# A change to a kernel

A Trainium2 kernel in raw Bass for eight cores. Each change is traced through the code before it is run; then its result is given, and at the end why.

## The inputs

The reference program's inputs, by name, type and shape, before any split over the cores:

~~~text
x: float32 [32, 64, 256]
ctx_2048: float32 [32, 64, 256]
itok_BxS_0_1023: int32 [32, 64]
g_xattn: float32 [4]
g_ffn: float32 [4]
L0_xattn_ln_w: float32 [256]
L0_xattn_ln_b: float32 [256]
L0_xattn_wq: float32 [2048, 256]
L0_xattn_wq_scale: float32 []
L0_xattn_q_in_scale: float32 [256]
L0_xattn_wqx: float32 [2048, 256]
L0_xattn_wqx_scale: float32 []
L0_xattn_qx_in_scale: float32 [256]
L0_xattn_wk: float32 [1024, 256]
L0_xattn_wk_scale: float32 []
L0_xattn_k_in_scale: float32 [256]
L0_xattn_wv: float32 [1024, 256]
L0_xattn_wv_scale: float32 []
L0_xattn_v_in_scale: float32 [256]
L0_xattn_w_kv_x: float32 [2048, 256]
L0_xattn_qln_w: float32 [128]
L0_xattn_qln_b: float32 [128]
L0_xattn_kln_w: float32 [128]
L0_xattn_kln_b: float32 [128]
L0_xattn_qxln_w: float32 [128]
L0_xattn_qxln_b: float32 [128]
L0_xattn_kxln_w: float32 [128]
L0_xattn_kxln_b: float32 [128]
L0_xattn_wproj: float32 [256, 4096]
L0_xattn_proj_w_scale: float32 []
L0_xattn_proj_in_scale: float32 []
L0_xattn_proj_smooth: float32 [4096]
L0_ffn_gate_w: float32 [32, 256]
L0_ffn_wg: float32 [32, 256, 176]
L0_ffn_wu: float32 [32, 256, 176]
L0_ffn_wd: float32 [32, 176, 256]
L0_ffn_swg: float32 [256, 352]
L0_ffn_swu: float32 [256, 352]
L0_ffn_swd: float32 [352, 256]
L1_xattn_q_w: float32 [256, 256]
L1_xattn_q_b: float32 [256]
L1_xattn_k_w: float32 [256, 256]
L1_xattn_k_b: float32 [256]
L1_xattn_v_w: float32 [256, 256]
L1_xattn_v_b: float32 [256]
L1_xattn_k_img_w: float32 [256, 256]
L1_xattn_k_img_b: float32 [256]
L1_xattn_v_img_w: float32 [256, 256]
L1_xattn_v_img_b: float32 [256]
L1_xattn_o_w: float32 [256, 256]
L1_xattn_o_b: float32 [256]
L1_xattn_norm_q_w: float32 [256]
L1_xattn_norm_k_w: float32 [256]
L1_xattn_norm_k_img_w: float32 [256]
L1_ffn_W_up: float32 [1024, 256]
L1_ffn_W_gate: float32 [1024, 256]
L1_ffn_W_down: float32 [256, 1024]
L2_xattn_Wq: float32 [256, 256]
L2_xattn_bq: float32 [256]
L2_xattn_Wkv: float32 [256, 512]
L2_xattn_bkv: float32 [512]
L2_xattn_Wp: float32 [256, 256]
L2_xattn_bp: float32 [256]
L2_ffn_gate_w: float32 [1024, 256]
L2_ffn_gate_b: float32 [1024]
L2_ffn_val_w: float32 [1024, 256]
L2_ffn_val_b: float32 [1024]
L2_ffn_out_w: float32 [256, 1024]
L2_ffn_out_b: float32 [256]
L3_xattn_W_kvc: float32 [256, 64]
L3_xattn_W_dq: float32 [256, 96]
L3_xattn_W_uq: float32 [96, 2048]
L3_xattn_W_qr: float32 [96, 1024]
L3_xattn_W_uk: float32 [64, 2048]
L3_xattn_W_kr: float32 [64, 64]
L3_xattn_W_uv: float32 [64, 2048]
L3_xattn_W_o: float32 [2048, 256]
L3_ffn_w_gate: float32 [1024, 256]
L3_ffn_w_up: float32 [1024, 256]
L3_ffn_w_down: float32 [256, 1024]
~~~

## The kernel

This version passes the check below. Parts that the changes do not touch are left out, as marked.

~~~python
import numpy as np
from contextlib import ExitStack
import concourse.bass as bass
from concourse import mybir
F32 = mybir.dt.float32
# ... lines 6 to 11 stand in the diff
AX = mybir.AxisListType
P = 128
CORES = 8
B_ALL, S, D = 32, 64, 256
B = B_ALL // CORES
T = B * S
NT = T // P
T_KEYS = B_ALL * S
NT_KEYS = T_KEYS // P
KD = D // P
BPT = P // S
# ... lines 23 to 34 left out
    def sb(self, name, shape, dt=F32):
        return self.ctx.enter_context(self.nc.sbuf_tensor(f"{self.name}_{name}", shape, dt))
    def ps(self, name, shape, dt=F32):
        return self.ctx.enter_context(self.nc.psum_tensor(f"{self.name}_{name}", shape, dt))
    def sem(self, name):
        s = self.sem_ctx.enter_context(self.nc.semaphore(f"{self.name}_{name}"))
        self.sems.append(s)
        return s
# ... lines 43 to 52 left out
class Steps:
    def __init__(self, eng, sem, first=0):
        self.eng, self.sem, self.first, self.count = eng, sem, first, 0
    def __call__(self, ins):
        self.count += 1
        ins.then_inc(self.sem, 1)
        self.eng.wait_ge(self.sem, self.first + self.count)
def tile_cols(n, size=P):
    return slice(n * size, (n + 1) * size)
SMALL = (("ln_w", KD), ("ln_b", KD), ("s_in", 4 * KD), ("w_s", 4), ("smooth", 32), ("proj", 2), ("head_ln", 8), ("gates", 8), ("l1x_gain", 2 * KD))
def small_columns(name):
    names = [n for n, _ in SMALL]
    first = sum(width for _, width in SMALL[:names.index(name)])
    return slice(first, first + SMALL[names.index(name)][1])
# ... lines 67 to 74 left out
ROPE = 64
def rope_table():
    half = ROPE // 2
# ... lines 78 to 115 left out
def in_turn(steps, order, units):
    furthest, nearest = (f(ahead for _, ahead, *_ in order) for f in (max, min))
    for m in range(-furthest, units - nearest):
        for name, ahead, *part in order:
            if 0 <= m + ahead < units:
                steps[name](m + ahead, *part)
L0_TENSOR_ORDER = (("turn_normal", 1), ("project", 2, 1), ("turn_probs", 0), ("score", 1), ("mix", 0), ("out", -1), ("project", 3, 0))
L0_SCALAR_ORDER = (("turned", 1), ("copy_probs", 0), ("normals", 2, 0), ("exp", 1), ("normals", 2, 1), ("scale_out", 0))
L0_VECTOR_ORDER = (("count", 2, 0), ("quantise", -1), ("shifts", 2, 0), ("count", 2, 1), ("soft", 1), ("shifts", 2, 1), ("norm_probs", 1))
def l0_xattn(nc, a, env):
    HD = P
    NG, BLOCKS = a["l0_w"].shape[0], a["l0_w"].shape[3]
    HP = (BLOCKS - 4) // 2
    SCALE = float(1.0 / np.sqrt(HD))
    X, HT, CT, ident = env.X, env.HT, env.CT, env.ident
    NORMS = HP + 1
    UNITS = NG * NT
# ... lines 133 to 135 left out
    with ExitStack() as hold:
        sb = lambda name, shape, dt=F32: hold.enter_context(nc.sbuf_tensor(f"l0x_{name}", shape, dt))
# ... lines 138 to 148 left out
        with Stage(nc, "l0x") as st:
            first, second = RowNorm(st, "first"), RowNorm(st, "second")
# ... lines 151 to 164 left out
            top, total, tinv = (st.sb(s, [P, 2 * BPT]) for s in ("top", "total", "tinv"))
# ... lines 166 to 172 left out
            ps_o = ps[:, 5:5 + BPT, 2 * P:2 * P + 2 * HP * S].rearrange("p b (c s) -> p b c s", s=S)
            ps_y = ps[:, 7, :].rearrange("p (n d) -> p n d", d=D)
            ps_h = ps[:, 7, :].rearrange("p (k n t) -> p k n t", k=KD, n=NT)
            names = ("ab_made", "counted", "aggregated", "prob_step", "var_made", "rstd_made", "shift_made", "normal_made", "n_turned", "qk_copied",
                     "scores_made", "soft_step", "exp_made", "probs_made", "p_turned", "p_copied", "o_made", "o_scaled", "y_step", "cat_made", "y_made", "added")
# ... lines 178 to 181 left out
            with st.block() as block:
                @block.sync
                def _(sp):
# ... lines 185 to 191 left out
                    sp.dma_start(CT[:, :, T:T_KEYS], ctxT[:, :, T:T_KEYS]).then_inc(rest_loaded, 16)
# ... lines 193 to 197 left out
                def _(pool):
# ... lines 199 to 207 left out
                    first.power(nc, env, pool)
                    second.power(nc, env, pool)
                    for m in range(UNITS):
# ... lines 211 to 214 left out
                def _(pe):
# ... lines 216 to 254 left out
                    def mix(m):
                        pe.wait_ge(g("p_copied"), m + 1)
                        for att in range(2):
                            for b in range(BPT):
                                rows = slice(b * S, (b + 1) * S)
                                ins = mm(ps_o[:, b, att * HP:(att + 1) * HP, :], value[rows, m % VALUES, att, :], pT[rows, att, :], start=True, stop=True)
                        ins.then_inc(g("o_made"), 1)
                    def out(m):
                        grp, n = divmod(m, NT)
                        pe.wait_ge(g("cat_made"), m + 1)
                        for c in range(2 * HP):
                            ins = mm(ps_y[:, n, :], cat[:, m % DEPTH, c, :], p_buf[:, grp % RING, c, :], start=(m == 0 and c == 0),
                                     stop=(m == UNITS - 1 and c == 2 * HP - 1))
# ... lines 268 to 274 left out
                    in_turn({"project": project, "turn_normal": turn_normal, "score": score, "turn_probs": turn_probs, "mix": mix, "out": out}, L0_TENSOR_ORDER, UNITS)
                @block.scalar
                def _(act):
                    def normals(m, att):
                        act.wait_ge(g("shift_made"), 2 * m + att + 1)
                        if att == 0 and m >= DEPTH:
                            act.wait_ge(g("n_turned"), m - DEPTH + 1)
                        for c in range(NORMS):
                            j = att * NORMS + c
                            ins = nc.scalar.activation(normal[:, m % DEPTH, j, :], ps_ab[:, att, c, :], ACT.Identity, scale=rstd[:, j:j + 1], bias=shift[:, j:j + 1])
                        if att == 0 and m >= VALUES:
                            act.wait_ge(g("o_made"), m - VALUES + 1)
                        ins = nc.scalar.copy(value[:, m % VALUES, att, :], ps_ab[:, att, HP + 1, :])
                        ins.then_inc(g("normal_made"), 1)
                    def turned(m):
                        act.wait_ge(g("n_turned"), m + 1)
                        act.wait_ge(g("scores_made"), m)
                        for att in range(2):
                            w = ln[:, 2 * att, :]
                            nc.scalar.activation(qT[:, att], ps_n[:, 3 * att:3 * att + HP, :].rearrange("p h (b s) -> p b h s", b=BPT), ACT.Identity,
                                                 scale=w[:, 0:1], bias=w[:, 1:2])
                            w = ln[:, 2 * att + 1, :]
                            ins = nc.scalar.activation(kT[:, att, :], ps_n[:, 3 * att + HP, :], ACT.Identity, scale=w[:, 0:1], bias=w[:, 1:2])
                        ins.then_inc(g("qk_copied"), 1)
                    def exp(m):
                        act.wait_ge(g("soft_step"), 2 * m + 2)
                        nc.scalar.activation(scores[:], scores[:], ACT.Exp, scale=SCALE).then_inc(g("exp_made"), 1)
# ... lines 302 to 304 left out
                    def scale_out(m):
                        act.wait_ge(g("o_made"), m + 1)
                        act.wait_ge(g("cat_made"), m)
                        for c in range(2 * HP):
                            ins = nc.scalar.activation(y[:, c, :].rearrange("p (b s) -> p b s", s=S), ps_o[:, :, c, :], ACT.Copy,
                                                       scale=inv_smooth[:, c // HP, m // NT, c % HP:c % HP + 1])
# ... lines 311 to 321 left out
                    for k in range(KD):
                        nc.scalar.activation(HT[:, k, :], ps_h[:, k].rearrange("p n t -> p (n t)"), ACT.Identity,
                                             scale=ln_w[:, k:k + 1], bias=ln_b[:, k:k + 1]).then_inc(HT_made, 1)
                    act.wait_ge(HT_made, KD)
                    act.wait_ge(scales_made, 1)
                    def scale_in(j):
                        for k in range(KD):
                            nc.scalar.activation(x_in[:, j, k, :], HT[:, k, :], ACT.Copy, scale=inv[:, j, k:k + 1]).then_inc(x_scaled, 1)
                    scale_in(0)
                    for j in range(len(LIN)):
# ... lines 332 to 334 left out
                        for k in range(KD):
                            nc.scalar.activation(xs[:, j, k, :], x_in[:, j, k, :], ACT.Copy, scale=s_out[:, j, k:k + 1]).then_inc(xs_made, 1)
                    in_turn({"normals": normals, "turned": turned, "exp": exp, "copy_probs": copy_probs, "scale_out": scale_out}, L0_SCALAR_ORDER, UNITS)
                @block.vector
                def _(dve):
# ... lines 340 to 350 left out
                    def shifts(m, att):
# ... lines 352 to 354 left out
                        nc.vector.scalar_tensor_tensor(out=shift[:, of(att)], in0=mv[:, of(att), 0], scalar=-1.0, in1=rstd[:, of(att)],
                                                       op0=ALU.mult, op1=ALU.mult).then_inc(g("shift_made"), 1)
# ... lines 357 to 362 left out
                    def norm_probs(m):
                        dve.wait_ge(g("exp_made"), m + 1)
                        link = Steps(dve, g("prob_step"), 2 * m)
                        flat = lambda v: v.rearrange("p a b t -> p (a b) t")
                        link(nc.vector.tensor_reduce(total[:], flat(scores[:]), AX.X, ALU.add))
                        link(nc.vector.reciprocal(tinv[:], total[:]))
# ... lines 369 to 379 left out
                    first.count(nc, dve, X)
                    for n in range(NT):
                        first.apply(nc, dve, h[:, n, :], X, n).then_inc(h_made, 1)
# ... lines 383 to 398 left out
                    in_turn({"count": count, "shifts": shifts, "soft": soft, "norm_probs": norm_probs, "quantise": quantise}, L0_VECTOR_ORDER, UNITS)
                    dve.wait_ge(g("y_made"), UNITS)
# ... lines 401 to 411 left out
def mx_limits(nc, link, low, hi, lo, largest):
    link(nc.vector.tensor_scalar(low, low, 0.25, 2.0 ** -126, ALU.mult, ALU.max))
    nc.vector.tensor_scalar(hi, low, largest, None, ALU.mult)
    nc.vector.tensor_scalar(lo, low, -largest, None, ALU.mult)
def mx_round(nc, link, x, work, shared, limits, out, fraction, largest):
# ... lines 417 to 422 left out
    mx_limits(nc, link, low, hi, lo, largest)
    link(nc.vector.tensor_tensor(split(work), split(work), wide(low), ALU.max))
    link(nc.vector.scalar_tensor_tensor(out=x, in0=work, scalar=c, in1=x, op0=ALU.mult, op1=ALU.add))
    link(nc.vector.scalar_tensor_tensor(out=out, in0=work, scalar=-c, in1=x, op0=ALU.mult, op1=ALU.add))
# ... lines 427 to 432 left out
LEAST = 1e-8
V_CHUNK = 512
V_CHUNKS = KD * T_KEYS // V_CHUNK
MX_WIDE = 1024
SUM_PIECES = 8
# ... lines 438 to 444 left out
TURNS = sorted([(first + 7 + half, "v", 2 * o + half) for o, first in enumerate(ROUND_VALUES_AT) for half in range(2)]
# ... lines 446 to 448 left out
class Ahead:
    def __init__(self, nc, a, env, sb):
        self.nc, self.a, self.env = nc, a, env
        self.w_v, self.w_k, self.k_bias, self.v_bias = sb("w_v", [P, KD, D]), sb("w_k", [P, KD, D]), sb("k_bias", [P, D]), sb("v_bias", [P, KD])
        self.stage = sb("stage", [P, 4, T_KEYS])
        self.rounded, self.mx = sb("rounded", [P, T_KEYS], BF16), sb("mx", [P, MX_WIDE], BF16)
# ... lines 455 to 458 left out
        self.junk = sb("junk", [P, SUM_PIECES, T_KEYS // SUM_PIECES], BF16)
        self.shifts = sb("shifts", [P, 2])
        self.sums, self.inv = sb("w_sums", [P, SUM_PIECES, 6]), sb("w_inv", [P, 6])
        names = ("v_loaded", "k_loaded", "cleared", "l1f_loaded", "l2f_loaded0", "l2f_loaded1", "l2f_loaded2", "mx_loaded0", "mx_loaded1", "mx_loaded2", "summed", "totalled", "gamma_step",
                 "scaled", "ternary0", "ternary1", "ternary2", "ternary3", "ternary4", "ternary5", "whole", "v_made", "v_copied", "v_step", "v_shifted", "v_clipped", "v_rounded",
                 "k_made", "k_read", "k_step", "parts_made", "mx_step", "mx_made", "turned", "copied")
        self.sem = {name: env.sem(f"ahead_{name}") for name in names}
# ... lines 466 to 472 left out
    def load(self, sp):
        a, g, env = self.a, self.sem, self.env
        H = a["l1f_downT"].shape[0]
        for j, w in enumerate(("up", "gate")):
            sp.dma_start(env.l1f_up[:, :, j * H:(j + 1) * H], a[f"l1f_{w}T"].rearrange("(k p) h -> p k h", p=P)).then_inc(g["l1f_loaded"], 16)
# ... lines 478 to 489 left out
    def sync(self, sp, b):
# ... lines 491 to 494 left out
        for j, at in enumerate(L2F_LOADS_AT):
            if b == at:
                if j < 2:
                    sp.wait_ge(g["v_rounded"], 2 * (j + 1))
                else:
                    sp.wait_ge(g["whole"], 8)
# ... lines 501 to 534 left out
    TOTALS = ((0, 3), (3, 5), (5, 6))
    def total(self, pe, i):
        first, last = self.TOTALS[i]
        pe.wait_ge(self.sem["summed"], 2 * last)
# ... lines 539 to 543 left out
    def turn(self, pe, kind, i):
# ... lines 545 to 557 left out
        ins.then_inc(g["turned"], 1)
# ... lines 559 to 567 left out
        for o, first in enumerate(ROUND_VALUES_AT):
# ... lines 569 to 579 left out
    def shift_values(self, act, o, half):
# ... lines 581 to 584 left out
        self.nc.scalar.activation(v, v, ACT.Identity, scale=self.v_inv[:, o:o + 1], bias=self.shifts[:, 0:1]).then_inc(self.sem["v_shifted"], 1)
    def whole_values(self, act, o, half):
        act.wait_ge(self.sem["v_clipped"], o + 1)
        if o > 0:
            act.wait_ge(self.sem["turned"], TURN["v", 1] + 1)
# ... lines 590 to 592 left out
        env, j = self.env, i
# ... lines 594 to 600 left out
    def round_ternary(self, act, j, step, half):
# ... lines 602 to 605 left out
        if step == 0:
            act.wait_ge(g["scaled"], 1 + (j >= 3) + (j == 5))
            self.nc.scalar.activation(w, w, ACT.Copy, scale=self.inv[:, j:j + 1]).then_inc(g[f"ternary{j}"], 1)
# ... lines 609 to 612 left out
        else:
            act.wait_ge(g[f"ternary{j}"], half + 3)
            self.nc.scalar.activation(out, w, ACT.Sign, bias=self.shifts[:, 1:2]).then_inc(g["whole"], 1)
    def magnitude(self, act, j, step):
# ... lines 617 to 619 left out
        each, width = SUM_PIECES // w.shape[1], w.shape[1] * w.shape[2] // SUM_PIECES
        act.wait_ge(g["summed"], 2 * j + step)
# ... lines 622 to 624 left out
        ins.then_inc(g["summed"], 1)
    def copy(self, act, kind, i):
        env = self.env
        act.wait_ge(self.sem["turned"], TURN[kind, i] + 1)
# ... lines 629 to 641 left out
        for o, first in enumerate(ROUND_VALUES_AT):
# ... lines 643 to 652 left out
    def scale(self, dve, i):
        g, env = self.sem, self.env
        first, last = self.TOTALS[i]
# ... lines 656 to 659 left out
        add, floor = (1e-8, 0.0) if i == 0 else (0.0, 1e-5)
        link = Steps(dve, g["gamma_step"], 2 * i)
        link(self.nc.vector.tensor_scalar(gamma, self.ps[:, 1, 0:last - first], 1.0 / count, add, ALU.mult, ALU.add))
        link(self.nc.vector.tensor_scalar(gamma, gamma, floor, None, ALU.max))
        self.nc.vector.reciprocal(self.inv[:, first:last], gamma).then_inc(g["scaled"], 1)
    def round_values(self, dve, o, part):
        g, ts = self.sem, self.nc.vector.tensor_scalar
        s, i = self.env.v_scale[:, o:o + 1], self.v_inv[:, o:o + 1]
        link = Steps(dve, g["v_step"], 5 * o + min(part, 2))
        if part < 2:
            dve.wait_ge(g["v_copied"], (o + 1) * T_KEYS // V_CHUNK)
# ... lines 671 to 680 left out
    def round_keys(self, dve, u, part):
        g, nc = self.sem, self.nc
        tt, ts = nc.vector.tensor_tensor, nc.vector.tensor_scalar
        link = Steps(dve, g["k_step"], sum(self.K_LINKS) * u + sum(self.K_LINKS[:part]))
# ... lines 685 to 701 left out
        elif part == 2:
# ... lines 703 to 705 left out
            else:
                dve.wait_ge(g["turned"], TURN["k", NT * u - 1] + 1)
# ... lines 708 to 714 left out
    def round_mx(self, dve, i, part):
# ... lines 716 to 720 left out
        link = Steps(dve, g["mx_step"], sum(self.MX_LINKS) * i + sum(self.MX_LINKS[:part]))
# ... lines 722 to 735 left out
        else:
            if i > 0:
                dve.wait_ge(g["turned"], TURN["mx", i - 1] + 1)
            nc.vector.tensor_tensor(split(self.mx[:]), split(x), least, ALU.max).then_inc(g["mx_made"], 1)
def l0_ffn(nc, a, env):
    E = a["l0f_gateT"].shape[1]
    TOTAL = a["l0f_down"].shape[0]
    ROUTED = TOTAL - a["L0_ffn_swd"].shape[0]
    TOP = 6
    GROUP = 2
# ... lines 746 to 750 left out
    PARTS, SLOT = 3, E
    rows = [min(P, TOTAL - b * P) for b in range(NB)]
    X, HT, ident, identb = env.X, env.HT, env.ident, env.identb
    with ExitStack() as hold:
        sb = lambda name, shape, dt=F32: hold.enter_context(nc.sbuf_tensor(f"l0f_{name}", shape, dt))
# ... lines 756 to 759 left out
        def load_weights(sp, i):
            first, last = i * GROUP * P, min((i + 1) * GROUP * P, TOTAL)
            sp.dma_start(up[:, i % RING, :, 0:last - first], a["l0f_up"][:, :, first:last]).then_inc(loaded[i % RING], 16)
            full = (last - first) // P
            if full:
                sp.dma_start(down[:, i % RING, 0:full, :], a["l0f_down"][first:first + full * P, :].rearrange("(r p) d -> p r d", p=P)).then_inc(loaded[i % RING], 16)
            if first + full * P < last:
                sp.dma_start(down[0:last - first - full * P, i % RING, full, :], a["l0f_down"][first + full * P:last, :]).then_inc(loaded[i % RING], 16)
# ... lines 768 to 770 left out
        with Stage(nc, "l0f_route") as st:
# ... lines 772 to 777 left out
            top, total, inv, more = (st.sb(s, [P, NT]) for s in ("top", "total", "inv", "more"))
# ... lines 779 to 781 left out
            gate_loaded, h_made, x_turned, x_copied, l_made, step, exp_made, found, one_made, parts_made, turned, copied = (st.sem(s) for s in names)
            wide = lambda v: v.unsqueeze(2).to_broadcast([P, NT, E])
            with st.block() as block:
# ... lines 785 to 796 left out
                def _(pe):
# ... lines 798 to 817 left out
                    ins.then_inc(turned, 1)
                @block.scalar
                def _(act):
# ... lines 821 to 827 left out
                    nc.scalar.activation(p[:], p[:], ACT.Exp).then_inc(exp_made, 1)
                    for i in LOTS[2]:
                        ahead.copy_values(act, ps_values, i)
                    act.wait_ge(turned, 1)
# ... lines 832 to 834 left out
                def _(dve):
# ... lines 836 to 842 left out
                    dve.wait_ge(exp_made, 1)
# ... lines 844 to 868 left out
            half, hid = (st.sb(s, [P, DEPTH, T]) for s in ("half", "hid"))
# ... lines 870 to 938 left out
def l1_xattn(nc, a, env):
    NH = 16
    HD = D // NH
# ... lines 942 to 944 left out
    X, ident, CT = env.X, env.ident, env.CT
    c_twice = env.c_twice = env.ctx.enter_context(nc.sbuf_tensor("c_twice", [P, KD, NT * BPT, 2, S], F32))
    with Stage(nc, "l1x") as st:
# ... lines 948 to 960 left out
        top, total, inv = (st.sb(s, [P, NT, NH]) for s in ("top", "total", "inv"))
        probsT, o, oT, y = st.sb("probsT", [P, NT, NH // 2, P]), st.sb("o", [P, NT, D]), st.sb("oT", [P, NT, KD, P]), st.sb("y", [P, NT, D])
        ps_first, ps_t, ps_o = st.ps("ps_first", [P, 2, 512]), st.ps("ps_t", [P, 2 * KD, P]), st.ps("ps_o", [P, NT, D])
# ... lines 964 to 968 left out
        names = ("k_loaded", "q_loaded", "v_loaded", "o_loaded", "bias_loaded", "zeroed", "masked", "xh_made", "x_turned", "x_copied", "c_copied",
                 "qk_made", "v_made", "step", "power_made", "root_made", "qk_normed", "qk_turned", "qk_copied", "keys_made", "value_step", "values_made",
                 "scores_made", "soft_step", "norm_step", "exp_made", "probs_made", "p_turned", "p_copied", "o_made", "o_copied", "o_turned", "oT_copied",
# ... lines 972 to 975 left out
        Q, K, V, O = range(4)
        with st.block() as block:
            @block.sync
            def _(sp):
                for j, w, loaded in ((K, "k_img", "k_loaded"), (Q, "q", "q_loaded"), (V, "v_img", "v_loaded")):
                    sp.dma_start(wT[:, j], a[f"l1x_{w}T"].rearrange("(k p) o -> p k o", p=P)).then_inc(g(loaded), 16)
                for j, w in ((Q, "q"), (K, "k_img"), (V, "v_img"), (O, "o")):
# ... lines 983 to 985 left out
            def _(pool):
# ... lines 987 to 992 left out
                nc.gpsimd.affine_select(out=head_mask[:], in_=head_mask[:], compare_op=ALU.is_ge, fill=0.0, base=0,
                                        pattern=[[-HD, HH]], channel_multiplier=1).then_inc(g("masked"), 1)
                pool.wait_ge(g("masked"), 3)
                nc.gpsimd.affine_select(out=head_mask[:], in_=head_mask[:], compare_op=ALU.is_ge, fill=0.0, base=HD - 1,
                                        pattern=[[HD, HH]], channel_multiplier=-1).then_inc(g("masked"), 1)
# ... lines 998 to 1004 left out
            def _(pe):
# ... lines 1006 to 1010 left out
                def project_values(n):
                    for b in range(BPT):
                        for k in range(KD):
                            ins = mm(ps_v[n][:, b, :], c_twice[:, k, n * BPT + b].rearrange("p h s -> p (h s)"), wT[:, V, k, :], start=(k == 0), stop=(k == KD - 1))
# ... lines 1015 to 1038 left out
                def mix(n):
# ... lines 1040 to 1043 left out
                    for j in range(NH // 2):
                        for b in range(BPT):
                            ins = mm(ps_o[b * S:(b + 1) * S, n, j * 2 * HD:(j + 1) * 2 * HD], probsT[:, n, j, b * S:(b + 1) * S],
                                     values[:, n, b, j * 2 * HD:(j + 1) * 2 * HD], start=True, stop=True)
                    ins.then_inc(g("o_made"), 1)
# ... lines 1049 to 1092 left out
            def _(act):
                def copy_qk(n):
                    act.wait_ge(g("qk_turned"), n + 1)
                    for j in range(2):
                        for k in range(KD):
                            ins = nc.scalar.activation(qkT[:, n, j, k, :], ps_t[:, j * KD + k, :], ACT.Copy, scale=gain[:, j, k:k + 1])
                    ins.then_inc(g("qk_copied"), 1)
                def exp(n):
                    act.wait_ge(g("soft_step"), 2 * n + 2)
                    nc.scalar.activation(scores[:, n], scores[:, n], ACT.Exp, scale=float(SCALE)).then_inc(g("exp_made"), 1)
# ... lines 1103 to 1105 left out
                def copy_mix(n):
                    act.wait_ge(g("o_made"), n + 1)
                    nc.scalar.copy(o[:, n, :], ps_o[:, n, :]).then_inc(g("o_copied"), 1)
# ... lines 1109 to 1126 left out
            def _(dve):
# ... lines 1128 to 1136 left out
                def spread_values(n):
# ... lines 1138 to 1140 left out
                    for b in range(BPT):
                        v = values[:, n, b, :].rearrange("p (j c) -> p j c", c=2 * HD)
                        ins = tt(v, v, pair_mask[:].rearrange("p h c -> p (h c)").unsqueeze(1).to_broadcast([P, NH // 2, 2 * HD]), ALU.mult)
                    ins.then_inc(g("values_made"), 1)
                def scale(n):
# ... lines 1146 to 1161 left out
                def norm_probs(n):
                    link = Steps(dve, g("norm_step"), 2 * n)
                    dve.wait_ge(g("exp_made"), n + 1)
                    link(nc.vector.tensor_reduce(total[:, n, :], scores[:, n], AX.X, ALU.add))
                    link(nc.vector.reciprocal(inv[:, n, :], total[:, n, :]))
# ... lines 1167 to 1179 left out
                for n in range(NT):
                    scale(n)
# ... lines 1182 to 1204 left out
    X, identb = env.X, env.identb
# ... lines 1206 to 1335 left out
class LowRank:
    LOADS = 7
    def __init__(self, nc, a, env):
        self.nc, self.a = nc, a
        self.ctx = env.ctx.enter_context(ExitStack())
        sb = lambda name, shape, dt=F32: self.ctx.enter_context(nc.sbuf_tensor(f"l3x_{name}", shape, dt))
        self.QC, self.KVC, self.HD, self.NH = a["L3_xattn_W_dq"].shape[1], a["L3_xattn_W_kvc"].shape[1], 128, a["l3x_uq"].shape[1]
# ... lines 1343 to 1346 left out
        raw = lambda name, width: self.ctx.enter_context(nc.sbuf_tensor(f"l3x_{name}", [self.HD, self.NH, width], F32))
# ... lines 1348 to 1379 left out
def l1_ffn(nc, a, env):
    H = a["l1f_downT"].shape[0]
    HK = H // P
    X, ident = env.X, env.ident
    upT, downT, gamma = env.l1f_up, env.l1f_down, env.l1f_gamma
    low = env.low_rank = LowRank(nc, a, env)
    with Stage(nc, "l1f") as st:
# ... lines 1387 to 1395 left out
        with st.block() as block:
# ... lines 1397 to 1403 left out
            def _(pe):
# ... lines 1405 to 1415 left out
                for b in range(HK):
                    for first, ps, read, done in ((0, ps_up, silu_made, up_made), (H, ps_gate, hidden_made, gate_made)):
                        if b >= DEPTH:
                            pe.wait_ge(read, b - DEPTH + 1)
                        for k in range(KD):
                            ins = nc.tensor.matmul(ps[:, b % DEPTH, 0:T], upT[:, k, first + b * P:first + (b + 1) * P], xT[:, k, :], start=(k == 0), stop=(k == KD - 1))
# ... lines 1422 to 1426 left out
            def _(act):
                act.wait_ge(x_turned, 1)
                nc.scalar.copy(xT[:].rearrange("p k (n t) -> p n k t", t=P), ps_x[:]).then_inc(x_copied, 1)
                for b in range(HK):
# ... lines 1431 to 1433 left out
                    nc.scalar.activation(act_up[:, b % DEPTH, :], ps_up[:, b % DEPTH, 0:T], ACT.Silu, scale=gamma[:, 0:1]).then_inc(silu_made, 1)
            @block.vector
            def _(dve):
# ... lines 1437 to 1440 left out
                for b in range(HK):
                    dve.wait_ge(silu_made, b + 1)
                    dve.wait_ge(gate_made, b + 1)
                    if b >= DEPTH:
                        dve.wait_ge(down_made, b - DEPTH + 1)
                    nc.vector.scalar_tensor_tensor(out=hidden[:, b % DEPTH, :], in0=ps_gate[:, b % DEPTH, 0:T], scalar=gamma[:, 1:2], in1=act_up[:, b % DEPTH, :],
                                                   op0=ALU.mult, op1=ALU.mult).then_inc(hidden_made, 1)
                dve.wait_ge(scale_made, 1)
                dve.wait_ge(down_made, HK)
# ... lines 1450 to 1457 stand in the diff
    for m in range(units):
        at = m * (T_KEYS // L2_BANK) % L2_BANKS
        long_first = at == L2_BANKS - 2
        widths = (2, 1, 1) if long_first else (1, 2, 1)
        firsts = (0, 2, 3) if long_first else (2, 0, 3)
        for k, (width, first) in enumerate(zip(widths, firsts)):
            banks = [(at + b) % L2_BANKS for b in range(width)]
            assert banks == list(range(banks[0], banks[0] + width))
            all_pieces.append((first * L2_BANK, width * L2_BANK, banks[0], max(last[b] for b in banks)))
            for b in banks:
                last[b] = L2_PIECES * m + k + 1
            at += width
    return all_pieces
def l2_xattn(nc, a, env):
    NH, HD, PARTS = L2_HEADS, L2_HEAD, L2_PARTS
    ROWS = PARTS * HD
    QSCALE = float(1.0 / np.sqrt(HD))
    X, ident, identb = env.X, env.ident, env.identb
    with ExitStack() as hold:
        sb = lambda name, shape, dt=F32: hold.enter_context(nc.sbuf_tensor(f"l2x_{name}", shape, dt))
        PAIR, BASE = 2, L2_BASE
        NB2 = NH // PAIR
        QT, KT, V, v_scale = sb("QT", [P, NB2, T], BF16), env.KT, env.V, env.v_scale
        q_scale, minus_q_scale = sb("q_scale", [P, NT, NH]), sb("minus_q_scale", [P, NT, NH])
        w_p = sb("w_p", [P, KD, D])
        p_bias = sb("p_bias", [P, D])
        with Stage(nc, "l2x_queries") as st:
# ... lines 1485 to 1487 left out
            qk, scale, inv = st.sb("qk", [P, NT, D]), st.sb("scale", [P, NT, NH]), st.sb("inv", [P, NT, NH])
            parts_wide = st.sb("parts", [P, NT, NH, BASE], BF16)
            parts = parts_wide[:, :, :, 0:ROWS].rearrange("p n h (a d) -> p (n h) a d", d=HD)
# ... lines 1491 to 1494 left out
            names = ("cleared", "loaded", "xh_made", "x_turned", "x_copied", "projected", "step", "parts_made", "turned", "copied")
            cleared, loaded, xh_made, x_turned, x_copied, projected, step, parts_made, turned, copied = (st.sem(s) for s in names)
            with st.block() as block:
# ... lines 1498 to 1509 left out
                def _(pe):
# ... lines 1511 to 1524 left out
                    for t in range(NT):
                        for j in range(NB2):
                            ins = nc.tensor.transpose(ps_t[:, t, j, :], parts_wide[:, t, PAIR * j:PAIR * (j + 1), :].rearrange("p h r -> p (h r)"), identb[:])
                        ins.then_inc(turned, 1)
                @block.scalar
                def _(act):
# ... lines 1531 to 1535 left out
                    for t in range(NT):
                        act.wait_ge(turned, t + 1)
                        nc.scalar.copy(QT[:, :, t * P:(t + 1) * P], ps_t[:, t]).then_inc(copied, 1)
                @block.vector
                def _(dve):
                    tt, ts = nc.vector.tensor_tensor, nc.vector.tensor_scalar
                    link = Steps(dve, step)
                    heads = qk[:].rearrange("p n (h d) -> p (n h) d", d=HD)
                    flat = lambda v: v[:].rearrange("p n h -> p (n h)")
                    wide = lambda v: flat(v).unsqueeze(2).to_broadcast([P, NT * NH, HD])
# ... lines 1546 to 1551 left out
                    link(nc.vector.tensor_reduce(flat(scale), heads, AX.X, ALU.max, apply_absolute_value=True))
                    link(ts(scale[:], scale[:], 1.0 / 127.0, LEAST, ALU.mult, ALU.max))
                    link(nc.vector.reciprocal(inv[:], scale[:]))
# ... lines 1555 to 1557 left out
                    link(nc.vector.tensor_copy(q_scale[:], scale[:]))
                    link(ts(minus_q_scale[:], scale[:], -1.0, None, ALU.mult))
                    dve.wait_ge(cleared, 1)
                    for part in range(PARTS):
                        link(nc.vector.tensor_copy(parts[:, :, part, :], heads))
                    dve.sem_inc(parts_made, 1)
        out = sb("out", [P, NT, D])
        with Stage(nc, "l2x") as st:
            WIDE, TURNS_OUT = T_KEYS // 2, L2_LAG + 1
            HT8 = NT_KEYS // 2
# ... lines 1568 to 1580 stand in the diff
            read_by = lambda m, j: L2_PIECES * (m + 1) if j else L2_PIECES * m + (1 if pieces[L2_PIECES * m][1] == WIDE else 2)
            larger_found = st.sem("larger_found")
            with st.block() as block:
                @block.sync
                def _(sp):
                    for m in range(UNITS):
                        p = m % TURNS_OUT
# ... lines 1588 to 1594 stand in the diff
                    nc.gpsimd.memset(ln255[:], LN255).then_inc(constant_made, 1)
                @block.tensor
                def _(pe):
                    def score(m, k):
                        h, n = divmod(m, NT)
                        rows = slice(h % PAIR * BASE, (h % PAIR + 1) * BASE)
                        first, width, bank, free_after = pieces[L2_PIECES * m + k]
                        if free_after > 0:
                            pe.wait_ge(exp_made, free_after)
                        for c in range(0, width, L2_BANK):
                            ins = nc.tensor.matmul(bank_of(bank, width)[:, c:c + L2_BANK], QT[rows, h // PAIR, n * P:(n + 1) * P],
                                                   KT[rows, h // PAIR, first + c:first + c + L2_BANK], start=True, stop=True)
                        ins.then_inc(s_made, 1)
                    def mix(m):
                        h, n = divmod(m, NT)
                        for j in range(2):
                            pe.wait_ge(turned[m % TURNS_OUT][j], 16 * (m // TURNS_OUT + 1))
                        group, of_group = divmod(h, L2_GROUP)
# ... lines 1613 to 1619 stand in the diff
                def _(act):
                    def exp(m, k):
                        h, n = divmod(m, NT)
# ... lines 1623 to 1634 stand in the diff
                        p = slice(m % DEPTH, m % DEPTH + 1)
                        if m >= DEPTH:
                            act.wait_ge(exp_made, L2_PIECES * (m - DEPTH + 1))
                        act.wait_ge(larger_found, m + 1)
                        nc.scalar.activation(shift[:, p], larger[:, p], ACT.Identity, scale=minus_q_scale[:, n, h:h + 1], bias=ln255[:, 0:1]).then_inc(shift_made, 1)
                    act.wait_ge(constant_made, 1)
                    for m in range(UNITS):
                        move(m)
                        for k in range(L2_PIECES):
                            exp(m, k)
                @block.vector
                def _(dve):
                    def find(m, k):
                        _, width, bank, _ = pieces[L2_PIECES * m + k]
                        dve.wait_ge(s_made, L2_PIECES * m + k + 1)
                        if m >= DEPTH and k == 0:
                            dve.wait_ge(larger_found, m - DEPTH + 1)
                        nc.vector.tensor_reduce(top[:, m % DEPTH, k:k + 1], bank_of(bank, width), AX.X, ALU.max).then_inc(topped, 1)
                    def largest(m):
                        p = slice(m % DEPTH, m % DEPTH + 1)
                        dve.wait_ge(topped, L2_PIECES * (m + 1))
# ... lines 1656 to 1666 stand in the diff
                            return
                        link = Steps(dve, summed, 3 * group)
                        if group > 0:
# ... lines 1670 to 1682 stand in the diff
            turned, scaled, y_made, y_read, added = (st.sem(s) for s in ("turned", "scaled", "y_made", "y_read", "added"))
            with st.block() as block:
                @block.tensor
                def _(pe):
                    for k in range(KD):
                        for n in range(NT):
                            ins = nc.tensor.transpose(ps_t[:, k, n * P:(n + 1) * P], out[:, n, k * P:(k + 1) * P], ident[:])
                    ins.then_inc(turned, 1)
                    pe.wait_ge(scaled, KD)
                    for n in range(NT):
# ... lines 1693 to 1696 left out
                def _(act):
                    act.wait_ge(turned, 1)
                    for k in range(KD):
                        nc.scalar.activation(oT[:, k, :], ps_t[:, k, :], ACT.Copy, scale=v_scale[:, k:k + 1]).then_inc(scaled, 1)
# ... lines 1701 to 1706 left out
def l3_xattn(nc, a, env):
    low = env.low_rank
    QC, KVC, HD, NH, LR, HALF, q_up, v_out = low.QC, low.KVC, low.HD, low.NH, low.LR, ROPE // 2, low.q_up, low.v_out
    LOOKBACK = 8
    SCALE = float(1.0 / np.sqrt(HD + ROPE).astype(np.float32))
    BIG = 1e30
    X, ident, CT = env.X, env.ident, env.CT
    with Stage(nc, "l3x") as st:
# ... lines 1715 to 1731 left out
        top, total, inv = (st.sb(s, [P, NT, NH]) for s in ("top", "total", "inv"))
        probsT, oT = st.sb("probsT", [P, NT, NH // 2, P]), st.sb("oT", [P, NT, NH // 2, P])
        ps = st.ps("ps", [P, 8, 512])
        two_banks = lambda bank, width: ps[:, bank:bank + 2, :].rearrange("p b c -> p (b c)").rearrange("p (h c) -> p h c", c=width)
# ... lines 1736 to 1742 left out
        names = ("indexed", "masked", "converted", "xh_made", "x_turned", "x_copied", "low_made", "low_copied",
                 "key_step", "key_made", "key_turned", "keys_copied", "values_made", "values_spread", "q_made", "rope_step",
                 "q_copied", "q_roped", "q_turned", "qT_copied", "mask_step", "masks_made", "scores_made", "s_read", "soft_step", "norm_step", "exp_made",
                 "probs_made", "p_turned", "p_copied", "o_made", "o_copied", "y_made", "added")
# ... lines 1747 to 1751 left out
        with st.block() as block:
# ... lines 1753 to 1763 left out
            def _(pe):
                mm = nc.tensor.matmul
                def project_queries(n, half):
# ... lines 1767 to 1769 left out
                    bank, width = q_bank(n, half), NH // 2 * LR
                    for c in range(2):
                        ins = mm(ps[:, bank + c, :], qcT[:, tile_cols(n)], q_up[:].rearrange("c h r -> c (h r)")[:, half * width + c * 512:half * width + (c + 1) * 512],
# ... lines 1773 to 1800 left out
                def mix(n):
                    pe.wait_ge(g("p_copied"), n + 1)
                    for bank in range(2):
                        pairs_of = slice(bank * NH // 4, (bank + 1) * NH // 4)
# ... lines 1805 to 1807 left out
                        ins.then_inc(g("o_made"), 1)
# ... lines 1809 to 1858 left out
            def _(act):
# ... lines 1860 to 1865 left out
                def exp(n):
                    act.wait_ge(g("soft_step"), 3 * n + 3)
                    nc.scalar.activation(scores[n], scores[n], ACT.Exp).then_inc(g("exp_made"), 1)
# ... lines 1869 to 1871 left out
                def copy_mix(n):
                    for bank in range(2):
                        act.wait_ge(g("o_made"), 2 * n + bank + 1)
                        pairs_of = slice(bank * NH // 4, (bank + 1) * NH // 4)
# ... lines 1876 to 1898 left out
            def _(dve):
# ... lines 1900 to 1959 left out
                def norm_probs(n):
                    dve.wait_ge(g("exp_made"), n + 1)
                    link = Steps(dve, g("norm_step"), 2 * n)
                    link(nc.vector.tensor_reduce(total[:, n, :], scores[n], AX.X, ALU.add))
                    link(nc.vector.reciprocal(inv[:, n, :], total[:, n, :]))
# ... lines 1965 to 1985 left out
    X, identb = env.X, env.identb
# ... lines 1987 to 2089 left out
class Env:
    def __init__(self, nc, a, ctx):
        sb = lambda name, shape, dt=F32: ctx.enter_context(nc.sbuf_tensor(name, shape, dt))
        self.sem = lambda name: ctx.enter_context(nc.semaphore(name))
        self.stored = self.sem("stored")
        self.X = sb("X", [P, NT, D])
        self.CT = sb("CT", [P, KD, T_KEYS])
# ... lines 2097 to 2103 left out
        self.gates = sb("gates", [P, 8])
        self.ctx = ctx
    def keep(self, nc, a):
        sb = lambda name, shape, dt=F32: self.ctx.enter_context(nc.sbuf_tensor(name, shape, dt))
        for layer, hidden, dt in (("l3f", a["L3_ffn_w_gate"].shape[0], BF16), ("l2f", a["l2f_outT"].shape[0], BF16), ("l1f", a["l1f_downT"].shape[0], F32)):
            up, down, gamma = sb(f"{layer}_up", [P, KD, 2 * hidden], dt), sb(f"{layer}_down", [P, hidden // P, D], dt), sb(f"{layer}_gamma", [P, 3])
            if layer == "l1f":
                self.l1f_up, self.l1f_down, self.l1f_gamma = up, down, gamma
            elif layer == "l2f":
                self.l2f_up, self.l2f_down, self.l2f_gamma = up, down, gamma
# ... lines 2114 to 2120 stand in the diff
STAGES = [l0_xattn, l0_ffn, l1_xattn, l1_ffn, l2_xattn, l2_ffn, l3_xattn, l3_ffn]
def program(nc, a, stages=None):
    with ExitStack() as ctx:
        env = Env(nc, a, ctx)
        env.keep(nc, a)
        Stage.used.clear()
        for stage in (STAGES if stages is None else stages):
            stage(nc, a, env)
        store(nc, a, env)
        Stage.used.pop().sem_ctx.close()
# ... lines 2131 to 2161 left out
def kernel(**inputs):
    import concourse.bacc as bacc
    from concourse.bass_utils import run_bass_kernel_spmd
    x = np.asarray(inputs["x"]).reshape(T_KEYS, D)
    ctxT = np.asarray(inputs["ctx_2048"]).reshape(T_KEYS, D).T
# ... lines 2167 to 2179 left out
~~~

## The check

Each version is built for the chip and then run in the instruction-level simulator with its race detector on. The run must end, and the outputs must be finite and agree with the reference within bounds. A version can fail by a data race, a semaphore race, a deadlock, NaN or inf, wrong values, a read of memory that it has not written, or a refusal by the build. The simulator fills memory that was never written with NaN and refuses most reads of bytes that still belong to an earlier tile. The race detector takes semaphore waits and drains, with what follows from them, as order. Queue order serves between TensorE's matmuls and transposes, except in the row-tile case below; on another engine it does not order a compute instruction's write after an earlier compute instruction's read, whatever the distance. It also counts as data races, when nothing orders them, two engines on one PSUM bank and 32-partition quadrant, reads included; two matmuls from different row tiles of one tiling mode into one bank and quadrant; and two Pool instructions in which different Q7 cores both read or both write the same 16 partitions, the cores being counted from each operand's start partition. A wait on an engine's compute instruction covers its earlier compute instructions. Most reads of SBUF or PSUM bytes last written under another tensor's name are refused, padding included.

## Change 1, to the kernel above

~~~diff
--- before.py
+++ after.py
@@ -6,6 +6,7 @@
 BF16 = mybir.dt.bfloat16
 I32 = mybir.dt.int32
 I16 = mybir.dt.int16
+F16 = mybir.dt.float16
 U16 = mybir.dt.uint16
 ALU = mybir.AluOpType
 ACT = mybir.ActivationFunctionType
@@ -1450,8 +1451,9 @@
                 nc.vector.scalar_tensor_tensor(out=X[:], in0=ps_y[:, :, 0:D], scalar=out_scale[:], in1=X[:], op0=ALU.mult, op1=ALU.add).then_inc(added, 1)
 L2_LAG = 2
 L2_TENSOR_ORDER = (("score", 1, 2), ("score", 2, 0), ("score", 2, 1), ("mix", -L2_LAG))
-L2_VECTOR_ORDER = (("find", 1, 2), ("largest", 1), ("widen", 0, 0), ("widen", 0, 1), ("find", 2, 0), ("find", 2, 1), ("finish", -L2_LAG))
-L2_GROUP, L2_WHOLE_DEPTH = 4, 3
+L2_VECTOR_ORDER = (("find", 1, 2), ("largest", 1), ("find", 2, 0), ("find", 2, 1), ("finish", -L2_LAG))
+L2_GROUP = 4
+F16_STEP = 2.0 ** -24
 L2_BANKS, L2_BANK, L2_PIECES = 7, 512, 3
 def score_pieces(units):
     last, all_pieces = [0] * L2_BANKS, []
@@ -1568,13 +1570,12 @@
             UNITS = NH * NT
             pieces = score_pieces(UNITS)
             LN255 = float(np.log(255.0))
-            whole = env.l1f_up[:].rearrange("p a b -> p (a b)").bitcast(I16).rearrange("p (d t) -> p d t", t=T_KEYS)
-            r, rT = st.sb("r", [P, TURNS_OUT, T_KEYS], BF16), st.sb("rT", [P, TURNS_OUT, NT_KEYS, P], BF16)
+            r, rT = st.sb("r", [P, TURNS_OUT, T_KEYS], I16), st.sb("rT", [P, TURNS_OUT, NT_KEYS, P], I16)
             top, larger, shift = st.sb("top", [P, DEPTH, L2_PIECES]), st.sb("larger", [P, DEPTH]), st.sb("shift", [P, DEPTH])
             sums, total, ln255 = st.sb("sums", [P, DEPTH, NT, L2_GROUP, L2_PIECES]), st.sb("total", [P, NT, L2_GROUP]), st.sb("ln255", [P, 1])
             ps_s, ps_o = st.ps("ps_s", [P, L2_BANKS * L2_BANK]), st.ps("ps_o", [P, NT, L2_GROUP * HD])
-            names = ("constant_made", "s_made", "topped", "shift_made", "exp_made", "widened", "o_made", "summed", "out_made")
-            constant_made, s_made, topped, shift_made, exp_made, widened, o_made, summed, out_made = (st.sem(s) for s in names)
+            names = ("constant_made", "s_made", "topped", "shift_made", "exp_made", "o_made", "summed", "out_made")
+            constant_made, s_made, topped, shift_made, exp_made, o_made, summed, out_made = (st.sem(s) for s in names)
             turned = [[st.sem(f"turned{p}{j}") for j in range(2)] for p in range(TURNS_OUT)]
             half = lambda j: slice(j * WIDE, (j + 1) * WIDE)
             bank_of = lambda bank, width: ps_s[:, bank * L2_BANK:bank * L2_BANK + width]
@@ -1588,7 +1589,7 @@
                         if m >= TURNS_OUT:
                             sp.wait_ge(o_made, m - TURNS_OUT + 1)
                         for j in range(2):
-                            sp.wait_ge(widened, 2 * m + j + 1)
+                            sp.wait_ge(exp_made, read_by(m, j))
                             sp.dma_start_transpose(rT[:, p, j * HT8:(j + 1) * HT8, :], r[:, p, half(j)]).then_inc(turned[p][j], 16)
                 @block.gpsimd
                 def _(pool):
@@ -1613,7 +1614,7 @@
                         if n == 0 and of_group == 0:
                             pe.wait_ge(out_made, group)
                         for t in range(NT_KEYS):
-                            ins = nc.tensor.matmul(ps_o[:, n, of_group * HD:(of_group + 1) * HD], rT[:, m % TURNS_OUT, t, :], V[:, t, h * HD:(h + 1) * HD], start=(t == 0), stop=(t == NT_KEYS - 1))
+                            ins = nc.tensor.matmul(ps_o[:, n, of_group * HD:(of_group + 1) * HD], rT[:, m % TURNS_OUT, t, :].bitcast(F16), V[:, t, h * HD:(h + 1) * HD], start=(t == 0), stop=(t == NT_KEYS - 1))
                         ins.then_inc(o_made, 1)
                     in_turn({"score": score, "mix": mix}, L2_TENSOR_ORDER, UNITS)
                 @block.scalar
@@ -1623,12 +1624,13 @@
                         group, of_group = divmod(h, L2_GROUP)
                         first, width, bank, _ = pieces[L2_PIECES * m + k]
                         if k == 0:
-                            if m >= L2_WHOLE_DEPTH:
-                                act.wait_ge(widened, 2 * (m - L2_WHOLE_DEPTH + 1))
+                            if m >= TURNS_OUT:
+                                for j in range(2):
+                                    act.wait_ge(turned[m % TURNS_OUT][j], 16 * (m // TURNS_OUT))
                             act.wait_ge(shift_made, m + 1)
                             if n == 0 and of_group == 0 and group >= DEPTH:
                                 act.wait_ge(summed, 3 * (group - DEPTH + 1))
-                        nc.scalar.activation(whole[:, m % L2_WHOLE_DEPTH, first:first + width], bank_of(bank, width), ACT.Exp, scale=q_scale[:, n, h:h + 1],
+                        nc.scalar.activation(r[:, m % TURNS_OUT, first:first + width], bank_of(bank, width), ACT.Exp, scale=q_scale[:, n, h:h + 1],
                                              bias=shift[:, m % DEPTH:m % DEPTH + 1], accum_out=sums[:, group % DEPTH, n, of_group, k:k + 1]).then_inc(exp_made, 1)
                     def move(m):
                         h, n = divmod(m, NT)
@@ -1656,11 +1658,6 @@
                         if m >= DEPTH:
                             dve.wait_ge(shift_made, m - DEPTH + 1)
                         nc.vector.tensor_reduce(larger[:, p], top[:, m % DEPTH, :], AX.X, ALU.max).then_inc(larger_found, 1)
-                    def widen(m, j):
-                        dve.wait_ge(exp_made, read_by(m, j))
-                        if m >= TURNS_OUT:
-                            dve.wait_ge(turned[m % TURNS_OUT][j], 16 * (m // TURNS_OUT))
-                        nc.vector.tensor_copy(r[:, m % TURNS_OUT, half(j)], whole[:, m % L2_WHOLE_DEPTH, half(j)]).then_inc(widened, 1)
                     def finish(m):
                         group, of_group = divmod(m, NT * L2_GROUP)
                         if of_group < NT * L2_GROUP - 1:
@@ -1670,13 +1667,13 @@
                             dve.wait_ge(out_made, group)
                         link(nc.vector.tensor_reduce(total[:], sums[:, group % DEPTH], AX.X, ALU.add))
                         link(nc.vector.reciprocal(total[:], total[:]))
-                        link(nc.vector.tensor_scalar(total[:], total[:], LEAST, None, ALU.max))
+                        link(nc.vector.tensor_scalar(total[:], total[:], LEAST, 1.0 / F16_STEP, ALU.max, ALU.mult))
                         dve.wait_ge(o_made, m + 1)
                         cols = slice(group * L2_GROUP * HD, (group + 1) * L2_GROUP * HD)
                         by_head = lambda v: v.rearrange("p n (h d) -> p n h d", d=HD)
                         nc.vector.tensor_tensor(by_head(out[:, :, cols]), by_head(ps_o[:]),
                                                 total[:].unsqueeze(3).to_broadcast([P, NT, L2_GROUP, HD]), ALU.mult).then_inc(out_made, 1)
-                    in_turn({"find": find, "largest": largest, "widen": widen, "finish": finish}, L2_VECTOR_ORDER, UNITS)
+                    in_turn({"find": find, "largest": largest, "finish": finish}, L2_VECTOR_ORDER, UNITS)
         with Stage(nc, "l2x_out") as st:
             oT, y = st.sb("oT", [P, KD, T]), st.sb("y", [P, NT, D])
             ps_t, ps_y = st.ps("ps_t", [P, KD, T]), st.ps("ps_y", [P, NT, D])
@@ -2114,7 +2111,7 @@
             else:
                 self.l3f_up, self.l3f_down = up, down
         self.KT = sb("KT", [P, L2_HEADS // 2, T_KEYS], BF16)
-        self.V, self.v_scale = sb("V", [P, NT_KEYS, D], BF16), sb("v_scale", [P, KD])
+        self.V, self.v_scale = sb("V", [P, NT_KEYS, D], F16), sb("v_scale", [P, KD])
         self.routing = self.ctx.enter_context(ExitStack())
         self.expert_of = self.routing.enter_context(nc.sbuf_tensor(
             "expert_of", [self.PARTS * self.E, a["l0f_down"].shape[0] - a["L0_ffn_swd"].shape[0]], BF16))
~~~

### Trace

1. The diff, hunk by hunk.
- `F16` is added as a dtype name.
- `L2_VECTOR_ORDER` loses both `widen` entries. `L2_WHOLE_DEPTH` goes and `F16_STEP` = 2^-24 arrives.
- `whole` (int16 view of `l1f_up`) goes, `r` and `rT` become I16, and semaphore `widened` goes.
- The SP transpose waits on `exp_made` instead of `widened`.
- `mix` reads `rT` bitcast to F16.
- `exp` waits on `turned` and writes `r[:, m % TURNS_OUT, ...]` directly.
- `widen` is deleted from the vector queue.
- `finish` folds 1/F16_STEP into `total`.
- `V` becomes F16.

2. Sizes: TURNS_OUT = L2_LAG + 1 = 3, T_KEYS = 2048, NT = 2, WIDE = 1024. bf16, int16 and fp16 are all 2 bytes, so `r`, `rT` and `V` keep their footprint. `whole` was only a view. Space does not move.

3. Numbers. An int16 n from 0 to 255 read as fp16 is the subnormal n·2^-24. `V` is filled with rounded values; if these are int8-sized integers, fp16 holds them exactly. PSUM then holds the old sum times 2^-24, and `1.0 / F16_STEP, ALU.max, ALU.mult` restores 2^24 after the clamp, in the right order. The Trainium skill does not say how the PE treats fp16 subnormals, so a risk of wrong values stays open here.

4. Operands. Matmul takes fp16 × fp16 into fp32 `ps_o`. The DMA page lists 2-byte data, naming bf16 and fp16, for the transpose; int16 is 2 bytes, but is not named. An AP bitcast was already used for `whole`. A small build risk remains.

5. Does the transpose read a finished half of `r`? `sp.wait_ge(exp_made, read_by(m, j))`. For unit 0, `at` = 0, widths (1, 2, 1), firsts (2, 0, 3): half 0 is piece 1, and `read_by(0, 0)` = 2. For a `long_first` unit piece 0 is 1024 wide at column 0, giving 3m + 1. Half 1 waits for 3(m + 1). Each count covers its columns.

6. Does `exp(m)` overwrite `r` while a transpose still reads it? At m = 3 it waits `turned[0][0]` and `turned[0][1]` for 16, which is unit 0's completion. At m = 7, slot 1, it waits for 32, units 1 and 4. The waits stand at k == 0, ahead of all three pieces. On one semaphore, unit m's transpose follows `exp(m)`, so two transposes never fill one count. This holds.

7. Is there a cycle? `exp(m)` needs transpose m−3, which needs `o_made` ≥ m−5, i.e. `mix(m-6)`. The PE issues `mix(m-6)` in turn m−4, before `score(m+2, ...)` in turn m, which needs exps near unit m. No instruction waits on something behind it.

8. Now the waits that left with `widen`. It held `dve.wait_ge(exp_made, read_by(m, j))` and a wait on `turned`. With j = 1 the first made the vector queue wait for every exp of unit m, so it also ordered vector reads of `sums`, which ACT writes through `accum_out=sums[:, group % DEPTH, n, of_group, k:k + 1]`. Which line orders those reads now?

9. `finish`, on the last unit of a group, runs `link = Steps(dve, summed, 3 * group)`, then `if group > 0:` with `dve.wait_ge(out_made, group)`, then `tensor_reduce(total[:], sums[:, group % DEPTH], ...)`. `out_made` is raised by the vector engine's own previous finish. `dve.wait_ge(o_made, m + 1)`, which would imply the exps through the transpose, stands three instructions after the reduce. The hunks and context give these lines without a gap.

10. Could another wait cover it transitively in the middle? Group 0 ends at unit 7, whose `finish(7)` runs in turn 9 behind `find(11, 0)` and `find(11, 1)`. Those wait on `s_made` for scores of unit 11, which reuse the 7 banks four per unit: unit 11's banks were last used by units 9 and 10. The PE waited for those exps before scoring, ACT issues exps in order, and a wait on an instruction covers earlier ones. So unit 7's sums are complete there. The middle groups are closed by this chain.

11. The tail has no unit four ahead. Let U = UNITS. `find(U-1, 2)` and `largest(U-1)` run in turn U−2. Turns U−2, U−1 and U contain `finish(U-4)`, `finish(U-3)`, `finish(U-2)`, which all return at once. Turn U+1 runs `finish(U-1)`. The newest score the vector queue has waited on is `score(U-1, 2)`, whose banks were last read by exps of unit U−2 at the latest, never of U−1. Nothing on this queue waits for `exp(U-1, *)`.

12. The converse order? `exp(U-1, 0)` waits `shift_made` ≥ U, whose `move(U-1)` waits `larger_found` ≥ U, which `largest(U-1)` raises. So ACT cannot begin unit U−1's exps until the vector engine has done `largest(U-1)`, after which that engine can go straight to the reduce of `sums`. ACT's wait on `summed` concerns group − DEPTH, an older slot. ACT's three accumulator writes for unit U−1 and the vector read of the same columns are thus unordered both ways.

13. Before the change, `widen(U-1, 1)` in turn U−1 waited for `exp_made` ≥ 3U, and `finish(U-1)` came after it. Only that removed line closed the tail.

14. What the early read would return: stale sums from group − DEPTH, or unwritten bytes if there are no more groups than DEPTH. The values of DEPTH and L2_HEADS are left out. A NaN or unwritten read is therefore a possible companion, while the unordered pair is there for any value.

15. Weighing: the missing order on `sums` in the last group is present on every schedule. Fp16 subnormals and the int16 transpose are only uncertain. The forecast is a data race between ACT's last `accum_out` writes and the final `tensor_reduce`, with an unwritten read as the lesser alternative.

Verdict before the run: it fails with a data race (chance of passing: 5 in 100).

### Result

The version failed with a data race.

~~~text
RaceCondition: Single-core race (core 0)
READ(l2x_sums) without proper synchronization with prior op WRITE(l2x_sums) which is Activation instruction #671, but this READ is only synchronized with Activation instructions through #670.
Prior Instruction I-6291 : ACT Activation out=[dt.int16@l2x_r_set:[[6144, 128], [1, 1024]], dt.float32@l2x_sums_set+34:[[48, 128], [1, 1]]] in=[dt.float32@l2x_ps_s_set+1024:[[3584, 128], [1, 1024]], dt.float32@l2x_shift_set:[[2, 128], [1, 1]], dt.float32@l2x_q_scale_set+15:[[32, 128], [1, 1]], 0] func=ActivationFunctionType.Exp  update:S[l2x_exp_made]++1
Current Instruction I-6647 : DVE TensorReduce wait:S[l2x_out_made]>=3 out=[dt.float32@l2x_total_set:[[8, 128], [1, 8]]] in=[dt.float32@l2x_sums_set+24:[[48, 128], [3, 8], [1, 3]]] op=AluOpType.add axis=AxisListType.X  update:S[l2x_summed]++1
~~~

## Trying a fix

Step 11 found this fault. `sums+34` is slot 1, unit 30, piece 1 (#671); `score(31, 2)` reuses bank 1, whose last reader is `exp(30, 0)`, #670. The `out_made>=3` reduce in `finish(31)` needs a wait for all 96 counts of `exp_made`, which `widen` had supplied.

~~~diff
--- before.py
+++ after.py
@@ -1666,4 +1666,5 @@
                         if group > 0:
                             dve.wait_ge(out_made, group)
+                        dve.wait_ge(exp_made, L2_PIECES * (m + 1))
                         link(nc.vector.tensor_reduce(total[:], sums[:, group % DEPTH], AX.X, ALU.add))
                         link(nc.vector.reciprocal(total[:], total[:]))
~~~

The wait covers every accumulator write of the group before the reduce: 24 counts per group, 96 at the last. Unit m's exps need only `largest(m)`, transposes and mixes of older units, and earlier `finish` calls, all ahead of this wait, so no cycle arises. No space is added. What remains open is hidden so far: fp16 subnormals in the matmul, the int16 transpose, and the left-out writers of `V`. These weigh less than the closed race. Chance of passing: 87 in 100.

The patched version passed the check.

The run confirms that the wait closes the race on `sums` and that no deadlock or second fault was hidden behind it; the patched version was not run on a chip. The patch cures the fault and keeps the whole change. For earlier groups the chain of step 10 already supplies the order, so there it adds none. It gives up only the overlap of the last reduce with the last exps, which was the fault. No other printed place needs mending.

## Why change 1 failed

The rule comes from the detector's message and the Trainium skill's architecture page: engines run independently, and unsynchronised access to the same memory is a hazard. An accumulator output needs a wait like any other write. Before the change, `dve.wait_ge(exp_made, read_by(m, j))` in `widen` protected these reads on the vector queue. A chip could read stale sums and scale the output wrongly (not run).

The trace in hindsight. The forecast was right. Steps 8 to 13 decided it: the removed `widen` wait, the bank chain that covers middle groups, and the tail where it ends. A phrase of step 12 is wrong: it calls the `sums` of group − DEPTH an older slot, but they are the earlier use of the same slot, `group % DEPTH`; its conclusion stands. Step 12 lists three unordered writes of unit 31. The message names unit 30, piece 1, and piece 2 follows it on the same queue, which makes five; step 11's bound of unit 30 allows that.

Step 14 left DEPTH and L2_HEADS open. The message's shapes give 2 and 16, hence 32 units and four groups, so the early read would find stale sums of group 1, not unwritten bytes.

The int16 transpose and the fp16 subnormals, doubted in steps 3 and 4, build and agree in the simulator in the patched version; on a chip they stay open.

To carry over. When a change removes a stage between a producer and a consumer, list what else its waits ordered, here accumulator outputs, and trace the last units, where the chain through reused PSUM banks runs out.
